# A change to a kernel

A Trainium2 kernel in Tile. Each change is traced through the code before it is run; then its result is given, and at the end why.

## The inputs

From the reference program:

~~~python
kernel_name = 'mk_gps_d1_gnn_r8_096f5d'
~~~

The reference program's inputs, by name, type and shape:

~~~text
x: float32 [1250, 512]
src: int32 [40000]
dst: int32 [40000]
L0_gnn_gate_W: float32 [512, 4]
L0_gnn_gate_b: float32 [4]
L0_gnn_Wl: float32 [4, 2, 512, 512]
L0_gnn_bl: float32 [4, 2, 512]
L0_gnn_Wr: float32 [4, 2, 512, 512]
L0_mix_ln1_g: float32 [2, 512]
L0_mix_ln1_b: float32 [2, 512]
L0_mix_ln2_g: float32 [2, 512]
L0_mix_ln2_b: float32 [2, 512]
L0_mix_Wq: float32 [2, 512, 512]
L0_mix_bq: float32 [2, 512]
L0_mix_Wk: float32 [2, 512, 512]
L0_mix_bk: float32 [2, 512]
L0_mix_Wv: float32 [2, 512, 512]
L0_mix_bv: float32 [2, 512]
L0_mix_Wo: float32 [2, 512, 512]
L0_mix_bo: float32 [2, 512]
L0_mix_proj: float32 [2, 256, 64]
L0_mix_W1: float32 [2, 512, 2048]
L0_mix_b1: float32 [2, 2048]
L0_mix_W2: float32 [2, 2048, 512]
L0_mix_b2: float32 [2, 512]
~~~

## The kernel

This version passes the check below. Parts that the changes do not touch are left out, as marked.

~~~python
from contextlib import ExitStack
import concourse.bass as bass
import concourse.tile as tile
from concourse import mybir
from concourse.masks import make_identity
F32 = mybir.dt.float32
FR = mybir.dt.float32r
F16 = mybir.dt.float16
I32 = mybir.dt.int32
AF = mybir.ActivationFunctionType
ALU = mybir.AluOpType
AX = mybir.AxisListType
N, D, E = 1250, 512, 40000
TP, NT = 128, 10
NP = NT * TP
KB = 4
H, DH, NBF = 8, 64, 256
NEXP = 4
CH = ((0, 3), (3, 3), (6, 4))
QG = ((0, 2), (2, 1), (3, 2), (5, 1), (6, 2), (8, 2))
NORM = 64.0 ** -0.25
EPS_K = 1e-4
EPS_LN = 1e-5
ROUND = 12582912.0
W = 32
ET = (E + 127) // 128
AW = N + W
def edge_groups(margin=6):
    groups, t = [], 0
    while t < ET:
        e = t + 1
        while e < ET and N * (((e + 1) / ET) ** 2 - (t / ET) ** 2) + margin <= W:
            e += 1
        groups.append((t, e))
        t = e
    return groups
GROUPS = edge_groups()
NG = len(GROUPS)
def f32(ap):
    return ap.bitcast(F32)
def weave(*streams):
    order = sorted((k / n, j) for j, (_, n) in enumerate(streams) for k in range(n))
    for _, j in order:
        next(streams[j][0], None)
    for g, _ in streams:
        for _ in g:
            pass
def rows(t):
    return min(TP, N - t * TP)
def width(c):
    return min(CH[c][1] * TP, N - CH[c][0] * TP)
class Net:
    def __init__(self, tc, io):
        self.tc, self.nc, self.io = tc, tc.nc, io
        self.adds = []
        self.ctx = ExitStack()
        nc = self.nc
        self.const = self.pool("const", 1)
        self.small = self.pool("small", 2)
        self.dram = self.pool("scratch", 1, bass.MemoryType.DRAM)
        self.ps = self.pool("ps", 2, bass.MemoryType.PSUM)
        self.ident = self.const.tile([128, 128], F32, name="ident")
        make_identity(nc, self.ident)
        self.ones_col = self.const.tile([128, 128], F32, name="ones_col")
        nc.gpsimd.memset(self.ones_col, 1.0)
        self.ones_r = self.const.tile([128, 256], FR, name="ones_r")
        nc.gpsimd.memset(self.ones_r.bitcast(F32), 1.0)
        self.epsk = self.const.tile([128, 1], F32, name="epsk")
        nc.gpsimd.memset(self.epsk, EPS_K)
        self.blk = self.const.tile([128, 2], FR, name="blk")
        nc.gpsimd.memset(self.blk.bitcast(F32), 0.0)
        for r in range(2):
            nc.gpsimd.memset(self.blk[r * 64 : r * 64 + 64, r : r + 1].bitcast(F32), 1.0)
    def pool(self, name, bufs, space=None, ctx=None, side=None):
        kw = {} if space is None else {"space": space}
        if space != bass.MemoryType.DRAM:
            kw["reuse_waits"] = "tile"
        return (ctx or self.ctx).enter_context(self.tc.tile_pool(name=name, bufs=bufs, side=side, **kw))
    def psum(self, tag, bufs):
        return self.ps.tile([128, 512], F32, name=tag, tag=tag, bufs=bufs)
    def load_vectors(self):
        nc, io = self.nc, self.io
        row = 0
        self.vcol = {}
        with self.tc.tile_pool(name="vec", bufs=1) as vp:
            raw = vp.tile([128, 128], F32, name="vraw")
# ... lines 87 to 96 left out
            self.vecs = self.const.tile([128, 128], F32, name="vecs")
            nc.vector.tensor_copy(self.vecs, pt[:, :128])
    def vec(self, name, i, m):
        c = self.vcol[name, i] + m
        return self.vecs[:, c : c + 1]
    def bcast(self, pool, ap, name):
        t = pool.tile([128, D], F32, name=name)
        self.nc.gpsimd.dma_start(t, ap.partition_broadcast(128))
        return t
    def split_w(self, pool, src, shape, name, bufs, stage=None, eng=None):
        nc = self.nc
        f = pool.tile(shape, F32, name=name + "f", tag=name + "f", bufs=stage or bufs)
        (eng or nc.sync).dma_start(f, src)
        hi = pool.tile(shape, FR, name=name + "h", tag=name + "h", bufs=bufs)
        lo = pool.tile(shape, FR, name=name + "l", tag=name + "l", bufs=bufs)
        nc.scalar.copy(hi, f)
        nc.gpsimd.tensor_sub(lo, f, f32(hi))
        return hi, lo
    def mm3(self, out, pairs):
        nc = self.nc
        n = len(pairs)
        for i, ((lh, ll), (rh, rl)) in enumerate(pairs):
            nc.tensor.matmul(out, lh, rh, start=i == 0, stop=False)
            nc.tensor.matmul(out, lh, rl, start=False, stop=False)
            nc.tensor.matmul(out, ll, rh, start=False, stop=i == n - 1)
    def ln_stats(self, xs, p=TP):
        nc, nt = self.nc, len(xs)
        small = lambda nm, *s: self.small.tile([TP, 4, *s], F32, name=nm)[:p, :nt]
        mv = small("mv", 2)
        for j, x in enumerate(xs):
            st = self.small.tile([TP, 6], F32, name="bst")[:p]
# ... lines 128 to 139 left out
    def normalize(self, out, x, rstd, nb, j):
        self.nc.vector.tensor_scalar(
            out, x, rstd[:, j : j + 1], nb[:, j : j + 1], op0=ALU.mult, op1=ALU.add
        )
    def transpose_split(self, zs, hi, lo, gb=None, work=None):
        nc = self.nc
        w = len(zs) * TP
        for kb in range(KB):
            pt = self.psum("tr", 2)
            for j, z in enumerate(zs):
                nc.tensor.transpose(
                    pt[:, j * TP : (j + 1) * TP], z[:, kb * 128 : (kb + 1) * 128], self.ident[:TP, :TP]
                )
            if gb is None:
                nc.scalar.copy(hi[:, kb, :w], pt[:, :w])
                nc.vector.tensor_sub(lo[:, kb, :w], pt[:, :w], f32(hi[:, kb, :w]))
            else:
                g, b, i = gb
                full = work("tfull")
                nc.scalar.activation(
                    full[:, :w], pt[:, :w], AF.Identity, bias=self.vec(b, i, kb), scale=self.vec(g, i, kb)
                )
                nc.vector.tensor_copy(hi[:, kb, :w], full[:, :w])
                nc.vector.tensor_sub(lo[:, kb, :w], full[:, :w], f32(hi[:, kb, :w]))
    def chunk_tile(self, c):
        return [self.yp.tile([128, KB, CH[c][1] * TP], FR, name="yc", tag=f"yc{c}", bufs=2) for _ in range(2)]
    def norm_transposed(self, xs, c, gb, work):
        rstd, nb = self.ln_stats(xs)
        zs = []
        for j, x in enumerate(xs):
            z = work("z")
            self.normalize(z, x, rstd, nb, j)
            zs.append(z)
        hi, lo = self.chunk_tile(c)
        self.transpose_split(zs, hi, lo, gb, work)
        return hi, lo
    def mix(self, layers=2, before=None, side=None):
        nc, io = self.nc, self.io
        self.xm_d = [self.dram.tile([NT, TP, D], F32, name=f"xm_d{i}") for i in range(3)]
        self.xt_d = [self.dram.tile([2, 128, KB, width(c)], F32, name=f"xt_d{c}") for c in range(3)]
        with ExitStack() as cx:
            self.yp = self.pool("y", 1, ctx=cx)
            self.op = self.pool("o", 1, ctx=cx)
            y = [None] * 3
            with ExitStack() as c1:
                self.work = self.pool("front", 1, ctx=c1)
                for c, (t0, n) in enumerate(CH):
                    xs, zs = [], []
                    for t in range(t0, t0 + n):
                        x = self.work.tile([TP, D], F32, name="x0", tag="x0", bufs=5)
                        if rows(t) < TP:
                            nc.gpsimd.memset(x[96:TP], 0.0)
                        nc.sync.dma_start(x[: rows(t)], io["x"][t * TP : t * TP + rows(t), :])
                        xs.append(x)
                    rstd, nb = self.ln_stats(xs)
                    for j, t in enumerate(range(t0, t0 + n)):
                        z = self.work.tile([TP, D], F32, name="xn", tag="xn", bufs=5)
                        self.normalize(z, xs[j], rstd, nb, j)
                        nc.scalar.dma_start(self.xm_d[0][t], z)
                        zs.append(z)
                    hi = self.work.tile([128, KB, 512], FR, name="xth", tag="xth", bufs=1)
                    lo = self.work.tile([128, KB, 512], FR, name="xtl", tag="xtl", bufs=1)
                    self.transpose_split(zs, hi, lo)
                    self.gates(c, hi, lo, self.work)
                    nc.scalar.dma_start(self.xt_d[c][0], f32(hi[:, :, : width(c)]))
                    nc.scalar.dma_start(self.xt_d[c][1], f32(lo[:, :, : width(c)]))
                    y[c] = self.norm_transposed(zs, c, ("ln1_g", "ln1_b", 0), lambda nm: self.work.tile([128, 512], F32, name=nm, tag="wt", bufs=8))
            for i in range(layers):
                with ExitStack() as c2:
                    x1, y2 = self.attention(i, y, self.pool("att", 1, ctx=c2))
                if before is not None and i == layers - 1:
                    before()
                with ExitStack() as c2:
                    y = self.mlp(i, x1, y2, self.pool("mlp", 1, ctx=c2), i == layers - 1, side)
    def attention(self, i, y, ap):
        nc, io = self.nc, self.io
        def yk(kb, c):
            w = CH[c][1] * TP
            return y[c][0][:, kb, :w], y[c][1][:, kb, :w]
        def yt(kb, t):
            c = 0 if t < 3 else 1 if t < 6 else 2
            o = (t - CH[c][0]) * TP
            return y[c][0][:, kb, o : o + TP], y[c][1][:, kb, o : o + TP]
        def f32t(nm, shape=(128, 512)):
            return ap.tile(list(shape), F32, name=nm, tag="f", bufs=8)
        def frt(nm):
            return ap.tile([128, 512], FR, name=nm, tag="r", bufs=10)
        PH = ap.tile([128, NBF], FR, name="PH")
        PL = ap.tile([128, NBF], FR, name="PL")
        pr = ap.tile([128, 2, DH], F32, name="praw")
        nc.scalar.dma_start(pr, io["proj"][i].rearrange("(b p) d -> p b d", p=128))
        pt = self.psum("tr", 2)
# ... lines 232 to 236 left out
        vt = ap.tile([TP, NT, H, 66], F32, name="vt")
        nc.gpsimd.memset(vt[:, :, :, 64:65], 1.0)
        nc.gpsimd.memset(vt[:, :, :, 65:66], 0.0)
        sv = ap.tile([66, H], F32, name="sv")
        def values():
            bv = f32t("bv")
            nc.gpsimd.dma_start(bv, io["bv"][i].partition_broadcast(128))
            W = []
            for kb in range(KB):
                f, hi, lo = f32t("wvf"), frt("wvh"), frt("wvl")
                nc.sync.dma_start(f, io["Wv"][i][kb * 128 : (kb + 1) * 128, :])
                nc.scalar.copy(hi, f)
                nc.gpsimd.tensor_sub(lo, f, f32(hi))
                W.append((hi, lo))
            yield
            for t in range(NT):
                pv = self.psum("mm", 3)
                self.mm3(pv[:TP, :], [(yt(kb, t), W[kb]) for kb in range(KB)])
                nc.vector.tensor_tensor(
                    vt[:, t, :, 0:64],
# ... lines 257 to 259 left out
                )
                yield
            acc = ap.tile([TP, H * 66], F32, name="vacc", tag="stk", bufs=7)
            v2 = vt.rearrange("p t h d -> p t (h d)")
            nc.gpsimd.tensor_add(acc, v2[:, 0], v2[:, 1])
            for t in range(2, NT):
                nc.gpsimd.tensor_add(acc[: rows(t)], acc[: rows(t)], v2[: rows(t), t])
            yield
            pv = self.psum("mm", 3)
            for h in range(H):
# ... lines 270 to 274 left out
        on = [self.op.tile([TP, n, D], F32, name="on", tag=f"on{c}", bufs=1) for c, (_, n) in enumerate(CH)]
        T, dg, cx = {}, {}, {}
        def project(nm, m):
            WH, WL = self.split_w(
                ap, io["W" + nm][i][:, m * 128 : (m + 1) * 128].rearrange("(kb p) f -> p kb f", p=128),
                [128, KB, 128], "wp", 2, 1,
            )
            bias = self.vec("b" + nm, i, m)
            for r in range(2):
                T[nm, 2 * m + r] = ap.tile([128, NP], FR, name="stk", tag="stk", bufs=7)
            d = ap.tile([TP, NT, 2], F32, name="dg", tag="dg" + nm, bufs=2)
            dg[nm, 2 * m], dg[nm, 2 * m + 1] = d[:, :, 0], d[:, :, 1]
            yield
            for c, (t0, n) in enumerate(CH):
                wd, s = n * TP, t0 * TP
                pq = self.psum("mm", 3)
                self.mm3(pq[:, :wd], [((WH[:, kb, :], WL[:, kb, :]), yk(kb, c)) for kb in range(KB)])
                full = f32t("qfull")
                nc.scalar.activation(full[:, :wd], pq[:, :wd], AF.Identity, bias=bias)
                for r in range(2):
                    S = T[nm, 2 * m + r]
                    rs, ro = slice(r * 64, r * 64 + 64), slice(64 - r * 64, 128 - r * 64)
                    nc.vector.tensor_copy(S[rs, s : s + wd], full[rs, :wd])
                    nc.gpsimd.tensor_sub(S[ro, s : s + wd], full[rs, :wd], f32(S[rs, s : s + wd]))
                sq = f32t("sq")
                nc.scalar.activation(sq[:, :wd], full[:, :wd], AF.Square)
                sqh, sql = frt("sqh"), frt("sql")
                nc.scalar.copy(sqh[:, :wd], sq[:, :wd])
                nc.gpsimd.tensor_sub(sql[:, :wd], sq[:, :wd], f32(sqh[:, :wd]))
                yield
                pd = self.psum("mm", 3)
                nc.tensor.matmul(pd[0:2, :wd], self.blk, sqh[:, :wd], start=True, stop=False)
                nc.tensor.matmul(pd[0:2, :wd], self.blk, sql[:, :wd], start=False, stop=True)
                dT = ap.tile([2, 512], F32, name="dT", tag="dT", bufs=1)
                nc.scalar.mul(dT[:, :wd], pd[0:2, :wd], 0.5 * NORM * NORM)
                pt = self.psum("tr", 2)
                for j in range(n):
                    nc.tensor.transpose(pt[:TP, j * 2 : j * 2 + 2], dT[:, j * TP : (j + 1) * TP], self.ident[:2, :2])
                nc.vector.tensor_copy(
                    d[:, t0 : t0 + n, :], pt[:TP, : n * 2].rearrange("p (t f) -> p t f", f=2)
                )
                yield
        def dash(S, t0, n):
            ps = self.psum("ds", 3)
            for j in range(n):
                t = t0 + j
                o = ps[:TP, j * NBF : (j + 1) * NBF]
                nc.tensor.matmul(o, S[:, t * TP : (t + 1) * TP], PH, start=True, stop=False)
                nc.tensor.matmul(o, S[:, t * TP : (t + 1) * TP], PL, start=False, stop=True)
            return ps
        def keys(h):
            S = T["k", h]
            nm = ap.tile([TP, 6], F32, name="nm", tag="nm", bufs=2)
            es = []
            for g in range(5):
                ps = dash(S, 2 * g, 2)
                mx = ap.tile([TP, 2], F32, name="mx", tag="mx", bufs=3)
# ... lines 332 to 347 left out
                eh = ap.tile([TP, 2, NBF], FR, name="eh", tag="eh", bufs=5)
                el = ap.tile([TP, 2, NBF], FR, name="el", tag="el", bufs=5)
# ... lines 350 to 353 left out
            m1 = ap.tile([TP, 1], F32, name="m1", tag="m1", bufs=2)
# ... lines 355 to 359 left out
            m2 = ap.tile([1, 1], F32, name="m2", tag="m2", bufs=2)
# ... lines 361 to 364 left out
            nmx = ap.tile([TP, 1], F32, name="nmx", tag="nmx", bufs=2)
            nc.vector.tensor_copy(nmx, pb[:TP, 0:1])
            u = ap.tile([TP, NT], F32, name="u", tag="u", bufs=2)
# ... lines 368 to 373 left out
            cf = ap.tile([TP, NT], F32, name="cf", tag="cf", bufs=2)
            nc.scalar.activation(cf, u, AF.Exp, bias=nmx, scale=-1.0)
            ch = ap.tile([TP, NT, 66], FR, name="cvh", tag="cvh", bufs=1)
            cl = ap.tile([TP, NT, 66], FR, name="cvl", tag="cvl", bufs=1)
            for a, b in ((0, 5), (5, 10)):
                cv = ap.tile([TP, 5, 66], F32, name="cv", tag="cv", bufs=1)
# ... lines 380 to 383 left out
                nc.vector.tensor_sub(cl[:, a:b], cv, f32(ch[:, a:b]))
            yield
            pc = self.psum("mm", 3)
            o = pc[:66, :NBF]
            for t in range(NT):
                k = slice(0, rows(t))
# ... lines 390 to 393 left out
            cT = ap.tile([66, NBF], F32, name="cT", tag="cT", bufs=1)
# ... lines 395 to 399 left out
            cxh = ap.tile([128, 2, 66], FR, name="cxh", tag="cxh", bufs=2)
            cxl = ap.tile([128, 2, 66], FR, name="cxl", tag="cxl", bufs=2)
# ... lines 402 to 406 left out
        def queries(h, then=None):
            S = T["q", h]
            et, qps, ots = {}, {}, {}
            def features(c):
                t0, n = CH[c]
                for g0, gn in QG:
# ... lines 413 to 415 left out
                    mx = ap.tile([TP, 2], F32, name="mx", tag="mx", bufs=3)
# ... lines 417 to 420 left out
                    nb = ap.tile([TP, 2], F32, name="nbq", tag="nbq", bufs=3)
# ... lines 422 to 448 left out
            def combine(c):
                wd = CH[c][1] * TP
                cxh, cxl = cx[h]
                po = self.psum("mm", 3)
                self.mm3(po[:66, :wd], [((cxh[:, b, :], cxl[:, b, :]), qps[c][b]) for b in range(2)])
                ots[c] = f32t("oT")
                nc.scalar.copy(ots[c][:66, :wd], po[:66, :wd])
            def divide(c):
# ... lines 457 to 463 left out
                rc = ap.tile([TP, 4], F32, name="rc", tag="rc", bufs=2)
# ... lines 465 to 479 left out
        def load_wo():
            WoH = [ap.tile([128, NP], FR, name="woh", tag="stk", bufs=7) for _ in range(2)]
            WoL = [ap.tile([128, NP], FR, name="wol", tag="stk", bufs=7) for _ in range(2)]
            for kb in range(KB):
                cs = slice(kb % 2 * D, kb % 2 * D + D)
                f = f32t("wof")
                nc.sync.dma_start(f, io["Wo"][i][kb * 128 : (kb + 1) * 128, :])
                nc.scalar.copy(WoH[kb // 2][:, cs], f)
                nc.gpsimd.tensor_sub(WoL[kb // 2][:, cs], f, f32(WoH[kb // 2][:, cs]))
                wo.append((WoH[kb // 2][:, cs], WoL[kb // 2][:, cs]))
            self.bo = ap.tile([128, D], F32, name="bo", tag="stk", bufs=7)
            nc.gpsimd.dma_start(self.bo, io["bo"][i].partition_broadcast(128))
        def attn_out(c):
            t0, n = CH[c]
            oh, ol = self.chunk_tile(c)
            self.transpose_split([on[c][:, j, :] for j in range(n)], oh, ol)
            xt = self.op.tile([TP, n, D], F32, name="x1", tag=f"on{c}", bufs=1)
            for j in range(n):
                t = t0 + j
                sl = slice(j * TP, (j + 1) * TP)
                po = self.psum("mm", 3)
                self.mm3(po, [((oh[:, kb, sl], ol[:, kb, sl]), wo[kb]) for kb in range(KB)])
                xb = f32t("xb")
                nc.sync.dma_start(xb, self.xm_d[i][t])
                nc.gpsimd.tensor_add(xb, xb, self.bo)
                x1[t] = xt[:, j, :]
                nc.vector.tensor_add(x1[t], po, xb)
            y2[c] = self.norm_transposed(x1[t0 : t0 + n], c, ("ln2_g", "ln2_b", i), f32t)
        weave((values(), 13), (project("k", 0), 7))
        weave((keys(0), 9), (project("q", 0), 7))
        for h in range(H):
# ... lines 511 to 515 left out
            if h // 2 < 3:
                streams.append((project("kq"[h % 2], h // 2 + 1), 7))
            weave(*streams)
        return x1, y2
    def mlp(self, i, x1, y2, mp, last, side=None):
        nc, io = self.nc, self.io
        def weights(m):
            W1 = self.split_w(
                mp, io["W1"][i][:, m * 128 : (m + 1) * 128].rearrange("(kb p) f -> p kb f", p=128),
                [128, KB, 128], "w1", 2,
            )
            W2 = self.split_w(mp, io["W2"][i][m * 128 : (m + 1) * 128, :], [128, D], "w2", 3, 2)
            return W1, W2
# ... lines 529 to 531 left out
        def work_tile(nm):
            return mp.tile([128, 512], F32, name=nm, tag="wt", bufs=6)
        for c in range(3):
# ... lines 535 to 537 left out
            acc = [self.psum("mm" if j < 2 else "ds", 3) for j in range(n)]
            def hidden(m):
                nonlocal ready
                (W1H, W1L), W2 = ready
                ph = self.psum("ds", 3)
                self.mm3(
                    ph[:, :wd],
                    [((W1H[:, kb, :], W1L[:, kb, :]), (y2h[:, kb, :wd], y2l[:, kb, :wd])) for kb in range(KB)],
                )
                if m < 15 or c < 2:
                    ready = weights((m + 1) % 16)
                full = mp.tile([128, 512], F32, name="hf", tag="hf", bufs=2)
                nc.scalar.activation(full[:, :wd], ph[:, :wd], AF.Gelu, bias=self.vec("b1", i, m))
                hh = mp.tile([128, 512], FR, name="hh", tag="hh", bufs=2)
                hl = mp.tile([128, 512], FR, name="hl", tag="hl", bufs=2)
                nc.vector.tensor_copy(hh[:, :wd], full[:, :wd])
                nc.vector.tensor_sub(hl[:, :wd], full[:, :wd], f32(hh[:, :wd]))
                return hh, hl, *W2
# ... lines 556 to 583 left out
    def prep_edges(self):
        nc, io = self.nc, self.io
        ep = self.const
        self.slo = ep.tile([128, ET], F32, name="slo")
        self.key = ep.tile([128, ET], F32, name="key")
        self.base = ep.tile([1, NG], F32, name="base")
        self.base_i = ep.tile([1, NG], I32, name="base_i")
        self.ctl = ep.tile([1, 2], I32, name="ctl")
        self.io_s = ep.tile([128, TP], F16, name="io_s")
        self.io_k = ep.tile([128, NT, W], F16, name="io_k")
# ... lines 594 to 597 left out
        with self.tc.tile_pool(name="edge", bufs=1) as p:
# ... lines 599 to 601 left out
            for nm in ("src", "dst"):
                raw = p.tile([128, 3, 128], I32, name=nm + "_i")
# ... lines 604 to 612 left out
                f[nm] = p.tile([128, 3, 128], F32, name=nm + "_f")
# ... lines 614 to 616 left out
            shi = p.tile([128, 3, 128], F32, name="shi")
            slo = p.tile([128, 3, 128], F32, name="slo_t")
            mn = p.tile([128, 3], F32, name="mn")
# ... lines 620 to 628 left out
            for x in (slo, shi, f["dst"]):
                pt = self.psum("mm", 3)
# ... lines 631 to 636 left out
            shi_e = p.tile([128, ET], F32, name="shi_e")
            nc.vector.tensor_copy(shi_e, tabs[1][:, :ET])
            dst_e = p.tile([128, ET], F32, name="dst_e")
# ... lines 640 to 644 left out
            row = p.tile([1, ET], F32, name="row")
# ... lines 646 to 650 left out
            pb = self.psum("mm", 3)
            nc.tensor.matmul(pb[:, :ET], self.ones_col[0:1, :], row, start=True, stop=True)
            rel = p.tile([128, ET], F32, name="rel")
            nc.vector.tensor_sub(rel, dst_e, pb[:, :ET])
            nc.vector.scalar_tensor_tensor(self.key, rel, float(NT), shi_e, op0=ALU.mult, op1=ALU.add)
            mx = p.tile([128, 1], F32, name="mx")
# ... lines 657 to 659 left out
            self.span = ep.tile([1, 1], F32, name="span")
            nc.vector.tensor_reduce(self.span, pt[0:1, :128], AX.X, ALU.max)
    def add_group(self, g, A, p, base, psum):
        nc = self.nc
        a, b = GROUPS[g]
        pt = psum()
        for t in range(a, b):
            ks = p.tile([128, TP], F16, name="ks", tag="ks", bufs=4)
            kd = p.tile([128, NT, W], F16, name="kd", tag="kd", bufs=4)
# ... lines 669 to 682 left out
    def decide(self, dmax):
        nc = self.nc
        v = self.small.tile([1, 4], F32, name="dv")
        nc.vector.tensor_reduce(v[:, 0:1], dmax, AX.X, ALU.max)
        nc.vector.tensor_scalar(v[:, 0:1], v[:, 0:1], 2048.0, None, op0=ALU.is_ge)
        nc.vector.tensor_scalar(v[:, 1:2], self.span, float(W), None, op0=ALU.is_ge)
        nc.vector.tensor_tensor(v[:, 2:3], v[:, 0:1], v[:, 1:2], op=ALU.max)
        nc.vector.tensor_scalar(v[:, 3:4], self.span, 1.0 / W, 1.0, op0=ALU.mult, op1=ALU.add)
        nc.vector.tensor_copy(self.ctl, v[:, 2:4])
    def general_A(self, A):
# ... lines 693 to 695 left out
        with self.tc.For_i(0, trips, 1):
            self.adds = []
            with self.tc.tile_pool(name="gen", bufs=1) as p:
# ... lines 699 to 704 left out
    def gates(self, c, hi, lo, p):
        nc, io = self.nc, self.io
        t0, n = CH[c]
        w = n * TP
        if c == 0:
            self.gw = self.const.tile([TP, NT, NEXP], F32, name="gw")
            self.gWH, self.gWL = self.split_w(
                p, io["gate_W"].rearrange("(kb p) f -> p kb f", p=128), [128, KB, NEXP], "gw_", 1, eng=nc.scalar
            )
            self.gb = p.tile([128, NEXP], F32, name="gb")
            nc.gpsimd.dma_start(self.gb, io["gate_b"].partition_broadcast(128))
        pl = self.psum("mm", 3)
        self.mm3(
            pl[:NEXP, :w],
            [((self.gWH[:, kb, :], self.gWL[:, kb, :]), (hi[:, kb, :w], lo[:, kb, :w])) for kb in range(KB)],
        )
        lt = p.tile([NEXP, 512], F32, name="lt", tag="lt", bufs=1)
        nc.scalar.copy(lt[:, :w], pl[:NEXP, :w])
        pt = self.psum("tr", 2)
        for j in range(n):
            nc.tensor.transpose(
                pt[:TP, j * NEXP : (j + 1) * NEXP], lt[:, j * TP : (j + 1) * TP], self.ident[:NEXP, :NEXP]
            )
        small = lambda nm, *s: self.small.tile([TP, 4, *s], F32, name=nm)[:, :n]
        bc = lambda a: a.unsqueeze(2).to_broadcast([TP, n, NEXP])
        g = small("gl", NEXP)
        nc.vector.tensor_tensor(
            g, pt[:TP, : n * NEXP].rearrange("p (t e) -> p t e", e=NEXP),
            self.gb[:TP].unsqueeze(1).to_broadcast([TP, n, NEXP]), op=ALU.add,
        )
        m = small("gm")
        nc.vector.tensor_reduce(m, g, AX.X, ALU.max)
        nc.vector.tensor_tensor(g, g, bc(m), op=ALU.subtract)
        nc.scalar.activation(g, g, AF.Exp)
        s = small("gs")
        nc.vector.tensor_reduce(s, g, AX.X, ALU.add)
        nc.vector.reciprocal(s, s)
        nc.vector.tensor_tensor(g, g, bc(s), op=ALU.mult)
        rank = small("grank", NEXP)
        nc.vector.memset(rank, 0.0)
        for a in range(NEXP):
            for b in range(a + 1, NEXP):
                ge = small("gge")
                nc.vector.tensor_tensor(ge, g[:, :, a], g[:, :, b], op=ALU.is_ge)
                nc.vector.tensor_add(rank[:, :, b], rank[:, :, b], ge)
                nc.vector.tensor_scalar(ge, ge, -1.0, 1.0, op0=ALU.mult, op1=ALU.add)
                nc.vector.tensor_add(rank[:, :, a], rank[:, :, a], ge)
        nc.vector.tensor_scalar(rank, rank, 2.0, None, op0=ALU.is_lt)
        nc.vector.tensor_tensor(self.gw[:, t0 : t0 + n, :], g, rank, op=ALU.mult)
    def aggregate(self, A, slow, p):
        nc, ivn = self.nc, self.ivn
        parts = 2 if slow else 1
        self.ag_d = [self.dram.tile([2, 128, KB, n * TP], F32, name=f"ag_d{c}{slow}") for c, (_, n) in enumerate(CH)]
        self.A_d = self.dram.tile([parts, NT, TP, NT * TP], F32, name=f"A_d{slow}")
        dmax = p.tile([1, 3], F32, name="dmax")
        xh = p.tile([TP, NT, D], FR, name="xnh")
        xl = p.tile([TP, NT, D], FR, name="xnl")
        for t in range(NT):
            f = p.tile([TP, D], F32, name="xnf", tag="xnf", bufs=3)
# ... lines 764 to 766 left out
        for c, (t0, n) in enumerate(CH):
            w = n * TP
            ac = []
            for k in range(parts):
                a = p.tile([TP, 4, NT, TP], FR, name="ac", tag="ac", bufs=parts)
# ... lines 772 to 779 left out
            pd = self.psum("mm", 3)
# ... lines 781 to 787 left out
            inv = p.tile([128, 512], F32, name="inv", tag="inv", bufs=2)[:, :w]
            pos = p.tile([128, 512], F32, name="pos", tag="pos", bufs=1)[:, :w]
# ... lines 790 to 797 left out
            for fb in range(KB):
                pa = self.psum("mm", 3)
# ... lines 800 to 805 left out
                full = p.tile([128, 512], F32, name="agf", tag="agf", bufs=2)[:, :w]
                nc.vector.tensor_mul(full, pa[:, :w], inv)
                hi = p.tile([128, 512], FR, name="agh", tag="agh", bufs=2)[:, :w]
                lo = p.tile([128, 512], FR, name="agl", tag="agl", bufs=2)[:, :w]
# ... lines 810 to 815 left out
    def layers(self, slow, p):
        nc, io, ivn = self.nc, self.io, self.ivn
        parts = 2 if slow else 1
        acc = []
        def residuals():
            for t in range(NT):
                a = p.tile([TP, D], F32, name="acc", tag="acc", bufs=NT)
                nc.scalar.dma_start(a, self.xm_d[2][t])
                b = p.tile([TP, D], F32, name="accx", tag="r", bufs=2)
                r_ = rows(t)
                nc.scalar.dma_start(b[:r_], io["x"][t * TP : t * TP + r_, :])
                nc.gpsimd.tensor_add(a[:r_], a[:r_], b[:r_])
                acc.append(a)
            self.final_consts(p)
        def weight(src):
            return [self.split_w(p, src[kb * 128 : (kb + 1) * 128, :], [128, D], "w", 10, 3) for kb in range(KB)]
        def first(e):
            wl, wr = weight(io["Wl"][e, 0]), weight(io["Wr"][e, 0])
            hs = []
            for c in range(3):
                w = width(c)
                act = []
                for d in (self.ag_d[c], self.xt_d[c]):
                    pr = []
                    for k in range(2):
                        us = []
                        for kb in range(KB):
                            a = p.tile([128, D], FR, name="sact", tag="sz", bufs=27)
                            nc.sync.dma_start(f32(a[:, :w]), d[k][:, kb, :w])
                            us.append(a)
                        pr.append(us)
                    act.append(pr)
                hi = p.tile([128, KB, w], FR, name=f"hh{c}")
                lo = p.tile([128, KB, w], FR, name=f"hl{c}")
                for m in range(KB):
                    ms = slice(m * 128, (m + 1) * 128)
                    ph = self.psum("mm", 3)
                    self.mm3(
                        ph[:, :w],
                        [
                            ((wt[kb][0][:, ms], wt[kb][1][:, ms]), (ac[0][kb][:, :w], ac[1][kb][:, :w]))
                            for wt, ac in ((wl, act[0]), (wr, act[1]))
                            for kb in range(KB)
                        ],
                    )
                    full = p.tile([128, 512], F32, name="hfull", tag="hfull", bufs=2)
                    nc.scalar.activation(full[:, :w], ph[:, :w], AF.Relu, bias=self.vec("bl", e, m))
                    nc.vector.tensor_copy(hi[:, m, :w], full[:, :w])
                    nc.vector.tensor_sub(lo[:, m, :w], full[:, :w], f32(hi[:, m, :w]))
                hs.append((hi, lo))
            return hs
        def ht(hs, kb, t):
            c = 0 if t < 3 else 1 if t < 6 else 2
            o = (t - CH[c][0]) * TP
            return hs[c][0][:, kb, o : o + rows(t)], hs[c][1][:, kb, o : o + rows(t)]
        def second(e, hs):
            wl, wr = weight(io["Wl"][e, 1]), weight(io["Wr"][e, 1])
            bl = p.tile([128, D], F32, name="bl1", tag="bl1", bufs=1)
# ... lines 874 to 877 left out
            for t in range(NT):
# ... lines 879 to 881 left out
                zh = p.tile([128, D], FR, name="zh", tag="sz", bufs=27)[:r_]
                zl = p.tile([128, D], FR, name="zl", tag="sz", bufs=27)[:r_]
# ... lines 884 to 886 left out
            for dt in range(NT):
                at = []
                for k in range(parts):
                    a = p.tile([TP, NT, TP], FR, name="at", tag=f"at{k}", bufs=3 - parts)
# ... lines 891 to 893 left out
                pr = self.psum("mm", 3)
                self.mm3(pr[:m_, :], [(ht(hs, kb, dt), wr[kb]) for kb in range(KB)])
                u = p.tile([TP, D], F32, name="u", tag="u", bufs=2)[:m_]
# ... lines 897 to 906 left out
                r = p.tile([TP, D], F32, name="r", tag="r", bufs=2)[:m_]
# ... lines 908 to 913 left out
    def final_consts(self, p):
        nc = self.nc
        self.jm = p.tile([TP, 3, 16], F32, name="jm")
        nc.gpsimd.iota(self.jm, pattern=[[0, 3], [1, 16]], base=-16, channel_multiplier=0,
                       allow_small_or_imprecise_dtypes=True)
        self.j16 = p.tile([TP, 2, 16], F32, name="j16")
        nc.gpsimd.iota(self.j16, pattern=[[0, 2], [1, 16]], base=0, channel_multiplier=0,
                       allow_small_or_imprecise_dtypes=True)
    def final(self, x1, p, out):
# ... lines 923 to 925 left out
        z = p.tile([TP, D], F32, name="z", tag="zf", bufs=2)[:n]
        self.normalize(z, x1, rstd, nb, 0)
        small = lambda nm, *s, dt=F32: self.small.tile([TP, *s], dt, name=nm)[:n]
# ... lines 929 to 951 left out
        fl = small("ffl", 3)
# ... lines 953 to 971 left out
    def run(self):
        tc, nc = self.tc, self.nc
        with self.ctx:
            self.load_vectors()
            ax = ExitStack()
            def before():
                self.A16 = self.pool("A16", 1, ctx=ax, side="right").tile([TP, NT, AW], F16, name="A16")
                nc.gpsimd.memset(self.A16, 0.0)
                self.prep_edges()
            def side(step, p):
                for g in range(NG * step // 48, NG * (step + 1) // 48):
                    self.add_group(g, self.A16, p, self.base_i, lambda: self.psum("tr", 2))
            self.mix(before=before, side=side)
            self.ivn = self.const.tile([TP, NT], F32, name="ivn")
# ... lines 986 to 991 left out
            with tc.If(flag > 0):
                with ExitStack() as cx:
                    A32 = self.pool("A32", 1, ctx=cx).tile([TP, NT, AW], F32, name="A32")
# ... lines 995 to 998 left out
_INS = [
# ... lines 1000 to 1004 left out
def kernel(**inputs):
# ... lines 1006 to 1009 left out
    arrays, io = {}, {}
    for name in _INS:
# ... lines 1012 to 1014 left out
        io[short] = nc.dram_tensor("in_" + name, a.shape, mybir.dt.from_np(a.dtype), kind="ExternalInput").ap()
    io["out"] = nc.dram_tensor("out", (N, D), F32, kind="ExternalOutput").ap()
# ... lines 1017 to 1021 left out
~~~

## The check

Each version is built for the chip and then run in the instruction-level simulator with its race detector on. The run must end, and the outputs must be finite and agree with the reference within bounds. A version can fail by a data race, a semaphore race, a deadlock, NaN or inf, wrong values, a read of memory that it has not written, or a refusal by the build. The simulator fills memory that was never written with NaN and refuses most reads of bytes that still belong to an earlier tile. Tile gives a tile its slot at its first write; tiles of one tag take their slots in the order in which the code first writes them, while other ready work may be reordered; a deadlock over slots is found when the kernel is built.

## Change 1, to the kernel above

~~~diff
--- before.py
+++ after.py
@@ -17,6 +17,7 @@
 H, DH, NBF = 8, 64, 256
 NEXP = 4
 CH = ((0, 3), (3, 3), (6, 4))
+PIECES = tuple((s, min(256, N - s)) for s in range(0, N, 256))
 QG = ((0, 2), (2, 1), (3, 2), (5, 1), (6, 2), (8, 2))
 NORM = 64.0 ** -0.25
 EPS_K = 1e-4
@@ -49,6 +50,11 @@
     return min(TP, N - t * TP)
 def width(c):
     return min(CH[c][1] * TP, N - CH[c][0] * TP)
+def take(g, n):
+    for _ in range(n):
+        next(g, None)
+        yield
+FILL = (6, 4)
 class Net:
     def __init__(self, tc, io):
         self.tc, self.nc, self.io = tc, tc.nc, io
@@ -61,10 +67,9 @@
         self.ps = self.pool("ps", 2, bass.MemoryType.PSUM)
         self.ident = self.const.tile([128, 128], F32, name="ident")
         make_identity(nc, self.ident)
-        self.ones_col = self.const.tile([128, 128], F32, name="ones_col")
+        self.ones_r = self.const.tile([128, 128], FR, name="ones_r")
+        self.ones_col = f32(self.ones_r)
         nc.gpsimd.memset(self.ones_col, 1.0)
-        self.ones_r = self.const.tile([128, 256], FR, name="ones_r")
-        nc.gpsimd.memset(self.ones_r.bitcast(F32), 1.0)
         self.epsk = self.const.tile([128, 1], F32, name="epsk")
         nc.gpsimd.memset(self.epsk, EPS_K)
         self.blk = self.const.tile([128, 2], FR, name="blk")
@@ -176,7 +181,10 @@
     def mix(self, layers=2, before=None, side=None):
         nc, io = self.nc, self.io
         self.xm_d = [self.dram.tile([NT, TP, D], F32, name=f"xm_d{i}") for i in range(3)]
-        self.xt_d = [self.dram.tile([2, 128, KB, width(c)], F32, name=f"xt_d{c}") for c in range(3)]
+        self.xt_d = self.dram.tile([2, 128, KB, NP], F32, name="xt_d")
+        self.xr_d = self.dram.tile([NEXP, KB, 128, NP], F32, name="xr_d")
+        fx = ExitStack()
+        self.fill = self.own_terms(self.pool("fill", 1, ctx=fx, side="right"))
         with ExitStack() as cx:
             self.yp = self.pool("y", 1, ctx=cx)
             self.op = self.pool("o", 1, ctx=cx)
@@ -201,16 +209,42 @@
                     lo = self.work.tile([128, KB, 512], FR, name="xtl", tag="xtl", bufs=1)
                     self.transpose_split(zs, hi, lo)
                     self.gates(c, hi, lo, self.work)
-                    nc.scalar.dma_start(self.xt_d[c][0], f32(hi[:, :, : width(c)]))
-                    nc.scalar.dma_start(self.xt_d[c][1], f32(lo[:, :, : width(c)]))
+                    cols = slice(t0 * TP, t0 * TP + n * TP)
+                    nc.scalar.dma_start(self.xt_d[0][:, :, cols], f32(hi[:, :, : n * TP]))
+                    nc.scalar.dma_start(self.xt_d[1][:, :, cols], f32(lo[:, :, : n * TP]))
                     y[c] = self.norm_transposed(zs, c, ("ln1_g", "ln1_b", 0), lambda nm: self.work.tile([128, 512], F32, name=nm, tag="wt", bufs=8))
             for i in range(layers):
                 with ExitStack() as c2:
                     x1, y2 = self.attention(i, y, self.pool("att", 1, ctx=c2))
-                if before is not None and i == layers - 1:
-                    before()
+                if i == layers - 1:
+                    for _ in self.fill:
+                        pass
+                    fx.close()
+                    if before is not None:
+                        before()
                 with ExitStack() as c2:
                     y = self.mlp(i, x1, y2, self.pool("mlp", 1, ctx=c2), i == layers - 1, side)
+    def own_terms(self, p):
+        nc, io = self.nc, self.io
+        for s, w in PIECES:
+            xt = [p.tile([128, KB, 256], FR, name="fx", tag=f"fx{k}", bufs=1) for k in range(2)]
+            for k in range(2):
+                nc.sync.dma_start(f32(xt[k][:, :, :w]), self.xt_d[k][:, :, s : s + w])
+            for e in range(NEXP):
+                for m in range(KB):
+                    WH, WL = self.split_w(
+                        p, io["Wr"][e, 0][:, m * 128 : (m + 1) * 128].rearrange("(kb p) f -> p kb f", p=128),
+                        [128, KB, 128], "fw", 2, 1,
+                    )
+                    ps = self.psum("fl", 1)
+                    self.mm3(
+                        ps[:, :w],
+                        [((WH[:, kb, :], WL[:, kb, :]), (xt[0][:, kb, :w], xt[1][:, kb, :w])) for kb in range(KB)],
+                    )
+                    o = p.tile([128, 256], F32, name="fo", tag="fo", bufs=2)
+                    nc.scalar.copy(o[:, :w], ps[:, :w])
+                    nc.scalar.dma_start(self.xr_d[e, m][:, s : s + w], o[:, :w])
+                    yield
     def attention(self, i, y, ap):
         nc, io = self.nc, self.io
         def yk(kb, c):
@@ -221,9 +255,9 @@
             o = (t - CH[c][0]) * TP
             return y[c][0][:, kb, o : o + TP], y[c][1][:, kb, o : o + TP]
         def f32t(nm, shape=(128, 512)):
-            return ap.tile(list(shape), F32, name=nm, tag="f", bufs=8)
-        def frt(nm):
-            return ap.tile([128, 512], FR, name=nm, tag="r", bufs=10)
+            return ap.tile(list(shape), F32, name=nm, tag="f", bufs=7)
+        def frt(nm, shape=(128, 512)):
+            return ap.tile(list(shape), FR, name=nm, tag="r", bufs=11)
         PH = ap.tile([128, NBF], FR, name="PH")
         PL = ap.tile([128, NBF], FR, name="PL")
         pr = ap.tile([128, 2, DH], F32, name="praw")
@@ -243,14 +277,16 @@
             nc.gpsimd.dma_start(bv, io["bv"][i].partition_broadcast(128))
             W = []
             for kb in range(KB):
-                f, hi, lo = f32t("wvf"), frt("wvh"), frt("wvl")
+                f = f32t("wvf")
+                hi = ap.tile([128, D], FR, name="wvh", tag="eh", bufs=5)
+                lo = ap.tile([128, D], FR, name="wvl", tag="el", bufs=5)
                 nc.sync.dma_start(f, io["Wv"][i][kb * 128 : (kb + 1) * 128, :])
                 nc.scalar.copy(hi, f)
                 nc.gpsimd.tensor_sub(lo, f, f32(hi))
                 W.append((hi, lo))
             yield
             for t in range(NT):
-                pv = self.psum("mm", 3)
+                pv = self.psum("mm", 2)
                 self.mm3(pv[:TP, :], [(yt(kb, t), W[kb]) for kb in range(KB)])
                 nc.vector.tensor_tensor(
                     vt[:, t, :, 0:64],
@@ -259,13 +295,13 @@
                     op=ALU.add,
                 )
                 yield
-            acc = ap.tile([TP, H * 66], F32, name="vacc", tag="stk", bufs=7)
+            acc = ap.tile([TP, H * 66], F32, name="vacc", tag="stk", bufs=6)
             v2 = vt.rearrange("p t h d -> p t (h d)")
             nc.gpsimd.tensor_add(acc, v2[:, 0], v2[:, 1])
             for t in range(2, NT):
                 nc.gpsimd.tensor_add(acc[: rows(t)], acc[: rows(t)], v2[: rows(t), t])
             yield
-            pv = self.psum("mm", 3)
+            pv = self.psum("mm", 2)
             for h in range(H):
                 nc.tensor.matmul(
                     pv[:66, h : h + 1], acc[:, h * 66 : (h + 1) * 66], self.ones_col[:, 0:1], start=True, stop=True
@@ -275,19 +311,21 @@
         on = [self.op.tile([TP, n, D], F32, name="on", tag=f"on{c}", bufs=1) for c, (_, n) in enumerate(CH)]
         T, dg, cx = {}, {}, {}
         def project(nm, m):
-            WH, WL = self.split_w(
-                ap, io["W" + nm][i][:, m * 128 : (m + 1) * 128].rearrange("(kb p) f -> p kb f", p=128),
-                [128, KB, 128], "wp", 2, 1,
+            wf, WH, WL = f32t("wf", (128, KB, 128)), frt("wh", (128, KB, 128)), frt("wl", (128, KB, 128))
+            nc.sync.dma_start(
+                wf, io["W" + nm][i][:, m * 128 : (m + 1) * 128].rearrange("(kb p) f -> p kb f", p=128)
             )
+            nc.scalar.copy(WH, wf)
+            nc.gpsimd.tensor_sub(WL, wf, f32(WH))
             bias = self.vec("b" + nm, i, m)
             for r in range(2):
-                T[nm, 2 * m + r] = ap.tile([128, NP], FR, name="stk", tag="stk", bufs=7)
+                T[nm, 2 * m + r] = ap.tile([128, NP], FR, name="stk", tag="stk", bufs=6)
             d = ap.tile([TP, NT, 2], F32, name="dg", tag="dg" + nm, bufs=2)
             dg[nm, 2 * m], dg[nm, 2 * m + 1] = d[:, :, 0], d[:, :, 1]
             yield
             for c, (t0, n) in enumerate(CH):
                 wd, s = n * TP, t0 * TP
-                pq = self.psum("mm", 3)
+                pq = self.psum("mm", 2)
                 self.mm3(pq[:, :wd], [((WH[:, kb, :], WL[:, kb, :]), yk(kb, c)) for kb in range(KB)])
                 full = f32t("qfull")
                 nc.scalar.activation(full[:, :wd], pq[:, :wd], AF.Identity, bias=bias)
@@ -302,10 +340,10 @@
                 nc.scalar.copy(sqh[:, :wd], sq[:, :wd])
                 nc.gpsimd.tensor_sub(sql[:, :wd], sq[:, :wd], f32(sqh[:, :wd]))
                 yield
-                pd = self.psum("mm", 3)
+                pd = self.psum("mm", 2)
                 nc.tensor.matmul(pd[0:2, :wd], self.blk, sqh[:, :wd], start=True, stop=False)
                 nc.tensor.matmul(pd[0:2, :wd], self.blk, sql[:, :wd], start=False, stop=True)
-                dT = ap.tile([2, 512], F32, name="dT", tag="dT", bufs=1)
+                dT = f32t("dT")[0:2]
                 nc.scalar.mul(dT[:, :wd], pd[0:2, :wd], 0.5 * NORM * NORM)
                 pt = self.psum("tr", 2)
                 for j in range(n):
@@ -383,7 +421,7 @@
                 nc.vector.tensor_copy(ch[:, a:b], cv)
                 nc.vector.tensor_sub(cl[:, a:b], cv, f32(ch[:, a:b]))
             yield
-            pc = self.psum("mm", 3)
+            pc = self.psum("mm", 2)
             o = pc[:66, :NBF]
             for t in range(NT):
                 k = slice(0, rows(t))
@@ -449,7 +487,7 @@
             def combine(c):
                 wd = CH[c][1] * TP
                 cxh, cxl = cx[h]
-                po = self.psum("mm", 3)
+                po = self.psum("mm", 2)
                 self.mm3(po[:66, :wd], [((cxh[:, b, :], cxl[:, b, :]), qps[c][b]) for b in range(2)])
                 ots[c] = f32t("oT")
                 nc.scalar.copy(ots[c][:66, :wd], po[:66, :wd])
@@ -478,8 +516,8 @@
         x1, y2 = [None] * NT, [None] * 3
         wo = []
         def load_wo():
-            WoH = [ap.tile([128, NP], FR, name="woh", tag="stk", bufs=7) for _ in range(2)]
-            WoL = [ap.tile([128, NP], FR, name="wol", tag="stk", bufs=7) for _ in range(2)]
+            WoH = [ap.tile([128, NP], FR, name="woh", tag="stk", bufs=6) for _ in range(2)]
+            WoL = [ap.tile([128, NP], FR, name="wol", tag="stk", bufs=6) for _ in range(2)]
             for kb in range(KB):
                 cs = slice(kb % 2 * D, kb % 2 * D + D)
                 f = f32t("wof")
@@ -487,7 +525,7 @@
                 nc.scalar.copy(WoH[kb // 2][:, cs], f)
                 nc.gpsimd.tensor_sub(WoL[kb // 2][:, cs], f, f32(WoH[kb // 2][:, cs]))
                 wo.append((WoH[kb // 2][:, cs], WoL[kb // 2][:, cs]))
-            self.bo = ap.tile([128, D], F32, name="bo", tag="stk", bufs=7)
+            self.bo = ap.tile([128, D], F32, name="bo", tag="stk", bufs=6)
             nc.gpsimd.dma_start(self.bo, io["bo"][i].partition_broadcast(128))
         def attn_out(c):
             t0, n = CH[c]
@@ -497,7 +535,7 @@
             for j in range(n):
                 t = t0 + j
                 sl = slice(j * TP, (j + 1) * TP)
-                po = self.psum("mm", 3)
+                po = self.psum("mm", 2)
                 self.mm3(po, [((oh[:, kb, sl], ol[:, kb, sl]), wo[kb]) for kb in range(KB)])
                 xb = f32t("xb")
                 nc.sync.dma_start(xb, self.xm_d[i][t])
@@ -515,6 +553,7 @@
                 streams.append((keys(h + 1), 9))
             if h // 2 < 3:
                 streams.append((project("kq"[h % 2], h // 2 + 1), 7))
+            streams.append((take(self.fill, FILL[i]), FILL[i]))
             weave(*streams)
         return x1, y2
     def mlp(self, i, x1, y2, mp, last, side=None):
@@ -535,7 +574,7 @@
             t0, n = CH[c]
             wd = width(c)
             y2h, y2l = y2[c]
-            acc = [self.psum("mm" if j < 2 else "ds", 3) for j in range(n)]
+            acc = [self.psum("mm" if j < 2 else "ds", 2 if j < 2 else 3) for j in range(n)]
             def hidden(m):
                 nonlocal ready
                 (W1H, W1L), W2 = ready
@@ -627,7 +666,7 @@
                 nc.vector.tensor_reduce(mn[r, b], f["dst"][r, b], AX.X, ALU.min)
             tabs = []
             for x in (slo, shi, f["dst"]):
-                pt = self.psum("mm", 3)
+                pt = self.psum("ds", 3)
                 for b in range(3):
                     n = 128 if b < 2 else full + 1
                     nc.tensor.transpose(pt[:, b * 128 : b * 128 + n], x[:n, b, :], self.ident[:n, :n])
@@ -648,7 +687,7 @@
             for g, (a, b) in enumerate(GROUPS):
                 nc.gpsimd.tensor_copy(row[:, a:b], self.base[:, g : g + 1].to_broadcast([1, b - a]))
             nc.vector.tensor_copy(self.base_i, self.base)
-            pb = self.psum("mm", 3)
+            pb = self.psum("mm", 2)
             nc.tensor.matmul(pb[:, :ET], self.ones_col[0:1, :], row, start=True, stop=True)
             rel = p.tile([128, ET], F32, name="rel")
             nc.vector.tensor_sub(rel, dst_e, pb[:, :ET])
@@ -713,7 +752,7 @@
             )
             self.gb = p.tile([128, NEXP], F32, name="gb")
             nc.gpsimd.dma_start(self.gb, io["gate_b"].partition_broadcast(128))
-        pl = self.psum("mm", 3)
+        pl = self.psum("mm", 2)
         self.mm3(
             pl[:NEXP, :w],
             [((self.gWH[:, kb, :], self.gWL[:, kb, :]), (hi[:, kb, :w], lo[:, kb, :w])) for kb in range(KB)],
@@ -777,7 +816,7 @@
                         nc.vector.tensor_sub(a[:, j], src, f32(ac[0][:, j]))
                     nc.scalar.dma_start(self.A_d[k, t0 + j], f32(a[:, j]).rearrange("p t d -> p (t d)"))
                 ac.append(a)
-            pd = self.psum("mm", 3)
+            pd = self.psum("mm", 2)
             seq = [(k, t) for k in range(parts) for t in range(NT)]
             for q, (k, t) in enumerate(seq):
                 nc.tensor.matmul(
@@ -796,7 +835,7 @@
                 nc.tensor.transpose(pt[:TP, j : j + 1], inv[0:1, j * TP : (j + 1) * TP], self.ident[0:1, 0:1])
             nc.vector.tensor_copy(ivn[:, t0 : t0 + n], pt[:TP, :n])
             for fb in range(KB):
-                pa = self.psum("mm", 3)
+                pa = self.psum("mm", 2)
                 fs = slice(fb * 128, (fb + 1) * 128)
                 seq = [(x, k, t) for t in range(NT) for x, k in ((xh, 0), (xl, 0), (xh, 1))[: parts + 1]]
                 for q, (x, k, t) in enumerate(seq):
@@ -830,36 +869,35 @@
         def weight(src):
             return [self.split_w(p, src[kb * 128 : (kb + 1) * 128, :], [128, D], "w", 10, 3) for kb in range(KB)]
         def first(e):
-            wl, wr = weight(io["Wl"][e, 0]), weight(io["Wr"][e, 0])
+            wl = weight(io["Wl"][e, 0])
             hs = []
             for c in range(3):
                 w = width(c)
                 act = []
-                for d in (self.ag_d[c], self.xt_d[c]):
-                    pr = []
-                    for k in range(2):
-                        us = []
-                        for kb in range(KB):
-                            a = p.tile([128, D], FR, name="sact", tag="sz", bufs=27)
-                            nc.sync.dma_start(f32(a[:, :w]), d[k][:, kb, :w])
-                            us.append(a)
-                        pr.append(us)
-                    act.append(pr)
+                for k in range(2):
+                    us = []
+                    for kb in range(KB):
+                        a = p.tile([128, D], FR, name="sact", tag="sz", bufs=27)
+                        nc.sync.dma_start(f32(a[:, :w]), self.ag_d[c][k][:, kb, :w])
+                        us.append(a)
+                    act.append(us)
                 hi = p.tile([128, KB, w], FR, name=f"hh{c}")
                 lo = p.tile([128, KB, w], FR, name=f"hl{c}")
                 for m in range(KB):
                     ms = slice(m * 128, (m + 1) * 128)
-                    ph = self.psum("mm", 3)
+                    ph = self.psum("mm", 2)
                     self.mm3(
                         ph[:, :w],
                         [
-                            ((wt[kb][0][:, ms], wt[kb][1][:, ms]), (ac[0][kb][:, :w], ac[1][kb][:, :w]))
-                            for wt, ac in ((wl, act[0]), (wr, act[1]))
+                            ((wl[kb][0][:, ms], wl[kb][1][:, ms]), (act[0][kb][:, :w], act[1][kb][:, :w]))
                             for kb in range(KB)
                         ],
                     )
-                    full = p.tile([128, 512], F32, name="hfull", tag="hfull", bufs=2)
-                    nc.scalar.activation(full[:, :w], ph[:, :w], AF.Relu, bias=self.vec("bl", e, m))
+                    full = p.tile([128, 512], F32, name="hfull", tag="hfull", bufs=4)
+                    s = CH[c][0] * TP
+                    nc.scalar.dma_start(full[:, :w], self.xr_d[e, m][:, s : s + w])
+                    nc.vector.tensor_add(full[:, :w], full[:, :w], ph[:, :w])
+                    nc.scalar.activation(full[:, :w], full[:, :w], AF.Relu, bias=self.vec("bl", e, m))
                     nc.vector.tensor_copy(hi[:, m, :w], full[:, :w])
                     nc.vector.tensor_sub(lo[:, m, :w], full[:, :w], f32(hi[:, m, :w]))
                 hs.append((hi, lo))
@@ -891,7 +929,7 @@
                     nc.sync.dma_start(f32(a).rearrange("p t d -> p (t d)"), self.A_d[k, dt])
                     at.append(a)
                 m_ = rows(dt)
-                pr = self.psum("mm", 3)
+                pr = self.psum("mm", 2)
                 self.mm3(pr[:m_, :], [(ht(hs, kb, dt), wr[kb]) for kb in range(KB)])
                 u = p.tile([TP, D], F32, name="u", tag="u", bufs=2)[:m_]
                 nc.vector.tensor_add(u, pr[:m_, :], bl[:m_, :])
~~~

### Trace

1. The hunks, in order.
 - Constants: `PIECES`, `take`, `FILL` are new.
 - `__init__`: `ones_r` goes from 256 to 128 columns and `ones_col` becomes its F32 view.
 - `mix`: one DRAM `xt_d` [2,128,KB,1280], new `xr_d` [4,4,128,1280], new right-side pool "fill", generator `self.fill`. The generator is drained and `fx.close()` run before `before()`.
 - `own_terms`: tags `fx0`, `fx1`, `fwf/h/l`, `fo`, PSUM tag `fl`.
 - `attention`: `f` 8 to 7, `r` 10 to 11, `stk` 7 to 6. The `Wv` splits go to tags `eh`/`el`, the `wp` split to `f`/`r`, `dT` to `f`; `mm` 3 to 2; a fill stream joins each head.
 - `mlp`, `gates`, `aggregate`, `second`: `mm` at 2. `prep_edges`: the `tabs` tiles move to `ds`.
 - `first`: the `Wr` half is replaced by a load of `xr_d` and an add; `hfull` goes to 4.

2. PSUM banks. Before: `tr` 2 + `mm` 3 + `ds` 3 = 8. After: 2 + 2 + 3 + `fl` 1 = 8. `psum` makes [128,512] F32, 2048 bytes, one bank, and the Trainium skill's PSUM page gives 8 banks. The total fits exactly.

3. Who needs three `mm` tiles at once? In `prep_edges`, `tabs` collects three PSUM tiles and `tabs[1]` is read after the loop. The changed line `pt = self.psum("ds", 3)` supplies three, and `pb` takes `mm`. In `mlp` with n = 4, j = 0,1 take both `mm` banks, j = 2,3 take two `ds` banks, and `ph` has the third. `add_group` is handed `self.psum("tr", 2)`, so it does not ask for `mm`. With n = 3, `ph` has two. No printed place holds three `mm`.

4. `mm` in the attention streams. `pq` is read by the activation in its own step, `pd` by `nc.scalar.mul` in its own step, `po` in `combine` by the copy next to it, `pv` of the loop over t by the add. None is carried across a yield, so in program order each bank's reader stands before the third request. The readers of `pc` are partly left out.

5. `stk` with six slots, each tile set against the one six before it in the order of first writes. Order: 0 k0, 1 k1, 2 vacc, 3 q0, 4 q1, 5 k2, 6 k3, 7 q2, 8 q3, 9 k4, 10 k5, 11 q4, 12 q5, 13 k6, 14 k7, 15 q6, 16 q7, 17–20 the Wo halves, 21 bo.
 - First wrap: k3 (6) is set against k0, finished by `keys(0)` before the head loop. q2 (7, h = 1) is set against k1, read by `keys(1)` at h = 0.
 - Middle: q4 (11, h = 3) is set against k2, read at h = 1; q5 against k3, read at h = 2.
 - Late: q6 (15, h = 5) is set against k4 from h = 3; q7 against k5 from h = 4.
 - Wo: q4, q5, k6, k7 and, for bo, q6 at h = 6. Called at h = 7, these are all earlier, and live tiles are q7 + 5 = 6. The call itself is left out, so nothing more is settled.

6. `eh`/`el` for `Wv`: four [128,512] tiles each in 5 slots, the same 2048 bytes as [128,2,256]. The last read is in the values loop, which `weave(values, project)` exhausts before `keys(0)` writes the first `eh`. No cycle.

7. `r` and `f`. In the first weave, `r` holds wh, wl, sqh, sql = 4 of 11. Later, `qps` adds four per live chunk if it uses `frt`; one chunk gives 8, and two held together with sqh/sql would give 12. The lines of `features` are left out, so this stays open. For `f`, a project step uses wf, or qfull + sq, or dT, none across a yield; `bv` is held through values. In `attn_out`, z ×4 + tfull = 5 of 7.

8. Fill trip counts. Pieces: s = 0, 256, 512, 768 with w = 256, and s = 1024 with w = 226; 5 × 16 = 80 yields. Takes: 8 × 6 + 8 × 4 = 80. The drain after layer 1's attention finishes the generator before `fx.close()`, so no fill tile outlives its pool, and A16 opens on the right only afterwards.

9. Bytes of `xt_d`. The chunks write columns 0–384, 384–768, 768–1280 from `hi`/`lo`, whose `:w` columns `transpose_split` fills. The padding rows of x are set by `memset(x[96:TP])`. Reads reach 1250, after the whole front loop in program order; Tile orders the DRAM tile's accesses by semaphores.

10. Bytes of `xr_d`. Written for all e, m over 0..1250. `first` reads 384, 384 and 482 columns, ending at 768 + 482 = 1250. Every read byte has a writer.

11. Arithmetic in `first`. The result is relu(ph + xr + bl): the `Wr` product is moved, with the same three-term split, and bias enters once. `tensor_add(full, full, ph)` has one PSUM input and one SBUF input on VectorE, within the PSUM page's limit of one. The DMA into `full` precedes the add, a tracked dependency.

12. `fl` reuse. `nc.scalar.copy(o, ps)` empties the bank before the next group's start. A lone group owns the bank, so the PSUM page's warning about two open groups does not apply.

13. `ones_r` at 128 columns. Printed reads are `ones_col[:, 0:1]` and `[0:1, :]` with 128 stationary columns. Any reader of columns 128–255 would lie in left-out lines.

14. SBUF during attention, in bytes, padded to 32.
 - att: PH, PL, praw 2560; vt, sv 21152; f 14336; r 22528; stk 30720; eh, el 20480; cvh, cvl, cv, cT 7680; cxh, cxl 2176; small tags about 1150. Sum about 122784.
 - y 40960, o 20480, fill 8192 + 10240 + 2048 = 20480.
 - const about 5850.
 - Together about 210560 against about 212,800, before the pool "small", whose printed tags take under 800; the tiles of `final` are left out.
 Against the old version: −5120 −10240 −2048 −2048 +2048 +20480 −1024 = +2048. It is narrow, but the printed tiles fit.

15. `layers`: hfull adds 4096. acc 20480, w 47104, sz 55296, hh/hl 40000, hfull 8192, at 10240 and the rest come to about 196000, plus const; this fits.

16. Weighing. No printed line yields a race, an unwritten read or a wrong value. The riskiest new access is the read of `xr_d` in `first`, closed by `nc.scalar.dma_start(self.xr_d[e, m][:, s : s + w], o[:, :w])` over 80 trips. What remains is the narrow SBUF total and the unseen tenants of `r`. The forecast is that the check passes, with a build refusal or slot deadlock as the main alternative.

Verdict before the run: it passes the check (chance of passing: 72 in 100).

### Result

The version passed the check.

## Why change 1 passed

A near version deadlocked:

~~~text
DeadlockException: Deadlock detected!
Tile sql_831 (needed by I-833, InstTensorTensor from kernel.py::339) is waiting for a slot of tag 'r' of pool 'att' (bufs=11); all of that tag's slots are held by sqh_830, wh_787, wl_788, wvh_763, wvh_769, wvh_775, wvh_781, wvl_764, wvl_770, wvl_776, wvl_782.
Tile mm_925 (needed by I-926, InstMatmult from kernel.py::124) is waiting for a slot of tag 'mm' (without tag= or offset=, a tile's tag is its name) of pool 'ps' (bufs=2); all of that tag's slots are held by mm_862, mm_900.
If the tiles on a line above must be live at the same time, raise bufs= for their tag or give some of them another tag.
  line 1053, in kernel: with tile.TileContext(nc) as tc:
~~~

From that version to this one:

~~~diff
--- before.py
+++ after.py
@@ -278,5 +278,7 @@
             W = []
             for kb in range(KB):
-                f, hi, lo = f32t("wvf"), frt("wvh"), frt("wvl")
+                f = f32t("wvf")
+                hi = ap.tile([128, D], FR, name="wvh", tag="eh", bufs=5)
+                lo = ap.tile([128, D], FR, name="wvl", tag="el", bufs=5)
                 nc.sync.dma_start(f, io["Wv"][i][kb * 128 : (kb + 1) * 128, :])
                 nc.scalar.copy(hi, f)
@@ -665,5 +667,5 @@
             tabs = []
             for x in (slo, shi, f["dst"]):
-                pt = self.psum("mm", 2)
+                pt = self.psum("ds", 3)
                 for b in range(3):
                     n = 128 if b < 2 else full + 1
~~~

The place that the message names is tag `r` in the first weave, `weave((values(), 13), (project("k", 0), 7))`. This change moves the `project` weights into that tag with `frt("wh", (128, KB, 128)), frt("wl", (128, KB, 128))`. Had the `Wv` halves stayed there, four `wvh` and four `wvl` would live until the last trip of the `for t in range(NT)` loop in `values`. With `wh`, `wl`, `sqh` and `sql` that makes 8 + 4 = 12 tiles against `bufs=11`. Before the change the weights had their own `wp` tags, so 8 + 2 = 10 fitted `bufs=10`.

The near version shows exactly that: `sql_831` waits for a slot while `sqh_830`, `wh_787`, `wl_788` and the eight `wvh`/`wvl` tiles hold all 11. The waiting `mm_925`, with `mm_862` and `mm_900` holding both slots, is likely a consequence; the message does not name their readers.

The lines that prevent it are `hi = ap.tile([128, D], FR, name="wvh", tag="eh", bufs=5)` and its `el` twin. Four tiles go into five slots of the same 2048 bytes, and `weave` exhausts `values` before `keys(0)` asks for an `eh`. `r` then needs 4 there. The deciding rule comes from the message: tiles live together must not outnumber their tag's slots.

On a chip. No chip run of this version is shown, and a pass in the simulator leaves that open.

The trace in hindsight. The forecast was right. Step 6, with the first-weave count in step 7 ("wh, wl, sqh, sql = 4 of 11"), decided it: moving `Wv` to `eh`/`el` is what leaves `r` at 4. Step 3 covers the other hunk between the two versions, the three `tabs` tiles moved from `mm` to `ds`; the message does not report that place. The trace did not count what `r` would hold otherwise, 12. The pass settles step 7's doubt about `qps` in `r`, step 5's `load_wo` timing, and the SBUF totals of steps 14 and 15, as far as build and simulator go. Those points, with part of step 4 (`pc`) and step 13, rested on left-out lines. The trace named no second fault.

To carry over. When a change moves tiles into a shared pool tag, count all tiles of that tag that woven streams keep live together, including those another stream holds across its yields, against `bufs`.
